# A change to a kernel

A Trainium2 kernel in Tile. Each change is traced through the code before it is run; then its result is given, and at the end why.

## The inputs

From the reference program:

~~~python
kernel_name = 'mk_gps_d2_gnn_r16_1d46fa'
~~~

The reference program's inputs, by name, type and shape:

~~~text
x: float32 [3125, 256]
src: int32 [100000]
dst: int32 [100000]
L0_gnn_W_ae: float32 [256, 512]
L0_gnn_b_ae: float32 [512]
L0_gnn_W1: float32 [512, 512]
L0_gnn_b1: float32 [512]
L0_gnn_W2: float32 [512, 256]
L0_gnn_b2: float32 [256]
L0_mix_Wq: float32 [256, 256]
L0_mix_Wkv: float32 [512, 256]
L0_mix_Wproj: float32 [256, 256]
L0_mix_bproj: float32 [256]
L0_ffn_W_gat: float32 [256, 16]
L0_ffn_att_src: float32 [4, 4]
L0_ffn_att_dst: float32 [4, 4]
L0_ffn_b_gat: float32 [16]
L0_ffn_ln_gamma: float32 [16]
L0_ffn_ln_beta: float32 [16]
L0_ffn_W1: float32 [4, 256, 512]
L0_ffn_b1: float32 [4, 512]
L0_ffn_W2: float32 [4, 512, 256]
L0_ffn_b2: float32 [4, 256]
L0_ffn_edge_index: int32 [2, 65536]
L1_gnn_W1: float32 [256, 256]
L1_gnn_W2: float32 [256, 256]
L1_mix_Wqkv: float32 [768, 256]
L1_mix_bqkv: float32 [768]
L1_mix_Wproj: float32 [256, 256]
L1_mix_bproj: float32 [256]
L1_mix_temperature: float32 [1, 8, 1, 1]
L1_ffn_Wr: float32 [256, 8]
L1_ffn_br: float32 [8]
L1_ffn_W1: float32 [8, 256, 256]
L1_ffn_b1: float32 [8, 256]
L1_ffn_g1: float32 [8, 256]
L1_ffn_be1: float32 [8, 256]
L1_ffn_m1: float32 [8, 256]
L1_ffn_v1: float32 [8, 256]
L1_ffn_W2: float32 [8, 256, 256]
L1_ffn_b2: float32 [8, 256]
L1_ffn_g2: float32 [8, 256]
L1_ffn_be2: float32 [8, 256]
L1_ffn_m2: float32 [8, 256]
L1_ffn_v2: float32 [8, 256]
L1_ffn_Wo: float32 [8, 256, 256]
L1_ffn_bo: float32 [8, 256]
~~~

## The kernel

This version passes the check below. Parts that the changes do not touch are left out, as marked.

~~~python
from contextlib import ExitStack
import concourse.bass as bass
import concourse.tile as tile
from concourse import mybir
from concourse._compat import with_exitstack
F32 = mybir.dt.float32
BF16 = mybir.dt.bfloat16
F32R = mybir.dt.float32r
I32 = mybir.dt.int32
AF = mybir.ActivationFunctionType
OP = mybir.AluOpType
AX = mybir.AxisListType
PSUM = bass.MemoryType.PSUM
DRAM = bass.MemoryType.DRAM
P = 128
N = 3125
C = 256
NT = 25
# ... lines 19 to 25 left out
SEG = 391
# ... lines 27 to 32 left out
HEADS, HD = 8, 32
W33 = HD + 1
LEFT, RIGHT = (0, 4), (5, 13)
# ... lines 36 to 39 left out
FAMILIES = [
# ... lines 41 to 46 left out
COLS = 782
# ... lines 48 to 51 left out
CHUNKS = [list(range(t, min(t + 4, NT))) for t in range(0, NT, 4)]
# ... lines 53 to 75 left out
def tile_gps_layers(ctx: ExitStack, tc: tile.TileContext, a: dict, out: bass.AP):
    nc = tc.nc
    PE, DVE, ACT, POOL = nc.tensor, nc.vector, nc.scalar, nc.gpsimd
    def pool(name, bufs=1, **kw):
        if kw.get("space") != DRAM:
            kw.setdefault("reuse_waits", "tile")
        return tc.tile_pool(name=name, bufs=bufs, **kw)
# ... lines 83 to 86 left out
    def row(name):
        at, w = ROW_AT[name]
        return rows[:, at:at + w]
    def col(name):
        at, w = COL_AT[name]
# ... lines 92 to 98 left out
    dinv = keep.tile([P, NT], F32, name="dinv")
    def load_w(p, name, k, queue=nc.scalar):
# ... lines 101 to 122 left out
    def layernorm(p, xs, act=False):
        n = len(xs)
        mv = p.tile([P, 4, 2], F32, name="ln_mv")
        for i, xt in enumerate(xs):
            st = p.tile([P, 6], F32, name="ln_st")
            DVE.bn_stats(st, xt)
            DVE.bn_aggr(mv[:, i, :], st)
        v = p.tile([P, 4], F32, name="ln_v")
        DVE.tensor_scalar(v[:, :n], mv[:, :n, 1], 1e-5, None, op0=OP.add)
        rs = p.tile([P, 4], F32, name="ln_rs")
        rsqrt_v(p, rs[:, :n], v[:, :n], [P, n], "ln")
        xn = p.tile([P, 4, C], F32, name="ln_xn")
        if act:
            off = p.tile([P, 4], F32, name="ln_off")
            DVE.scalar_tensor_tensor(off[:, :n], mv[:, :n, 0], -1.0, rs[:, :n], op0=OP.mult, op1=OP.mult)
        for i, xt in enumerate(xs):
            if act:
                ACT.activation(xn[:, i, :], xt, AF.Identity, scale=rs[:, i:i + 1], bias=off[:, i:i + 1])
                continue
            DVE.tensor_scalar(
                xn[:, i, :], xt, mv[:, i, 0:1], rs[:, i:i + 1], op0=OP.subtract, op1=OP.mult
            )
        return xn
# ... lines 146 to 155 left out
    def row_of(ps, tag, dst, src, w=P):
# ... lines 157 to 162 left out
    xn_dram = dram.tile([NT, P, C], F32, name="xn_dram")
# ... lines 164 to 167 left out
    ks = dram.tile([P * COLS + P * 32, 1], F32, name="ks")
# ... lines 169 to 183 left out
    def turns(work, n):
        for _ in range(n):
            next(work, None)
# ... lines 187 to 190 left out
    def tables(p, ps, families):
        _, tiles, nb = windows_of(families)
# ... lines 193 to 195 left out
        at = 0
        POOL.memset(end, 0)
        for b, w, room, n in families:
            e = at + n * room
            POOL.iota(
                tab[:, at:e].rearrange("p (n k) -> p n k", k=room), pattern=[[32 * w, n], [1, room]],
                base=32 * b, channel_multiplier=0,
            )
            POOL.iota(
                end[:, at:e].rearrange("p (n k) -> p n k", k=room)[:, :, room - 1], pattern=[[w, n]], base=b + w,
                channel_multiplier=0,
            )
            at = e
        POOL.iota(tab[:, at:], pattern=[[0, nt - at]], base=0, channel_multiplier=0)
        nd_i = p.tile([2 * nb, P], I32, name="b_nd_i")
# ... lines 211 to 215 left out
        DVE.tensor_scalar(base, tab, float(NT), None, op0=OP.mult)
# ... lines 217 to 220 left out
        tc_i = p.tile([P, nb], I32, name="b_tc")
        DVE.tensor_copy(tc_i, cp[:, :nb])
        kc_i = p.tile([P, nb], I32, name="b_kc")
# ... lines 224 to 228 left out
        DVE.tensor_scalar(kcol, kc_i, float(P), None, op0=OP.mult)
        behind = p.tile([P, nb], F32, name="b_behind")
        DVE.tensor_scalar(behind, cp[:, nb:2 * nb], float(NPAD), None, op0=OP.mult)
        yield base, thr, kcol, behind
    def firsts(p, ps, key, seg):
        n = key.shape[1] // seg
        fp = ps.tile([P, 512], F32, name="b_fp", tag="b")
        for s in range(n):
            PE.transpose(fp[:, s * P:(s + 1) * P], key[:, s * seg:s * seg + 1].to_broadcast([P, P]), ident)
        first = p.tile([P, n * P], F32, name="b_first")
        ACT.copy(first, fp[:, :n * P])
        return first
    def find(p, p3, name, bufs, first, seg, thr, n, kd):
        nf = first.shape[1]
        junk = p.tile([P, max(nf, seg)], BF16, name="b_junk")
        less = p.tile([P, n], F32, name="b_less" + name)
        DVE.tensor_scalar(less, thr, -1.0, 1.0, op0=OP.mult, op1=OP.add)
        r = p.tile([P, n], F32, name="b_r" + name)
        ri = p.tile([P, n], I32, name="b_ri" + name)
        c = p.tile([P, n], F32, name="b_c" + name)
        rows_ = {}
        for j0 in range(0, n + 5, 5):
            if j0 < n:
                s = slice(j0, j0 + 5)
                for j in range(j0, j0 + 5):
                    ACT.activation(
                        junk[:, :nf], first, AF.Sign, bias=less[:, j:j + 1], accum_out=r[:, j:j + 1]
                    )
                DVE.tensor_scalar(r[:, s], r[:, s], -0.5, 0.5 * nf - 1.0, op0=OP.mult, op1=OP.add)
                DVE.tensor_scalar(r[:, s], r[:, s], 0.0, float(seg), op0=OP.max, op1=OP.mult)
                DVE.tensor_copy(ri[:, s], r[:, s])
                for j in range(j0, j0 + 5):
                    rows_[j] = p3.tile([P, seg], F32, name="b_rows", tag="rows", bufs=bufs)
                    nc.gpsimd.indirect_dma_start(
                        out=rows_[j], out_offset=None, in_=kd,
                        in_offset=bass.IndirectOffsetOnAxis(ap=ri[:, j:j + 1], axis=0),
                    )
            if j0:
                for j in range(j0 - 5, j0):
                    ACT.activation(
                        junk[:, :seg], rows_[j], AF.Sign, bias=less[:, j:j + 1], accum_out=c[:, j:j + 1]
                    )
            yield
        DVE.tensor_scalar(c, c, -0.5, 0.5 * seg, op0=OP.mult, op1=OP.add)
        DVE.tensor_add(c, c, r)
        return c
    def gather(p, p3, c, kcol, kd, nb):
        DVE.tensor_add(c, c, kcol)
        ci = p.tile([P, nb], I32, name="b_ci")
        DVE.tensor_copy(ci, c)
        got = []
        for j in range(nb):
            t = p3.tile([P, P + 1], F32, name="b_got", bufs=nb)
# ... lines 282 to 284 left out
            got.append(t)
        return got
    def over(p, got, behind, dst):
        short = p.tile([P, len(got)], F32, name="b_short")
        for j, t in enumerate(got):
            DVE.tensor_tensor(short[:, j:j + 1], t[:, P:], behind[:, j:j + 1], op=OP.is_lt)
        DVE.tensor_reduce(dst, short, AX.X, OP.max)
    def halves(p3, ps, got, base, lo, hi, tag="rows"):
        nb = len(got)
        for j0 in range(0, nb, 4):
# ... lines 295 to 297 left out
            for i, j in enumerate(js):
                PE.transpose(gp_[:, i * P:(i + 1) * P], got[j][:, :P], ident)
            ki = p3.tile([P, 512], I32, name="b_ki", tag=tag, bufs=4)
            DVE.tensor_copy(ki[:, :w], gp_[:, :w])
            hi_i = p3.tile([P, 512], I32, name="b_hi_i", tag=tag, bufs=4)
# ... lines 303 to 306 left out
            DVE.tensor_copy(lo[:, s], ki[:, :w])
            yield
            DVE.tensor_sub(hi[:, s], hi_i[:, :w], base[:, s])
            yield
    def summed(families):
        windows, _, _ = windows_of(families)
        wi, ranges = 0, []
        while wi < len(windows):
            d0, n, top = windows[wi][0], 0, 1
            while wi < len(windows) and n + windows[wi][1] <= 20:
                top = max(top, windows[wi][2])
                n += windows[wi][1]
                wi += 1
            if top > 1:
                if ranges and ranges[-1][1] == d0:
                    ranges[-1][1] = d0 + n
                else:
                    ranges.append([d0, d0 + n])
        return ranges
    def products(p2, ps, families, lo, hi, done, group=16, sums=None):
        windows, tiles, nb = windows_of(families)
        hot = {}
        def one_hot(m):
            s = slice(group * m, group * m + group)
            wide = NT * max(w for _, w, _ in tiles[s])
            u = p2.tile([P, group // 2, P, 2], BF16, name="b_ul")
            DVE.tensor_tensor(
                u, lo[:, s].rearrange("p (m j) -> p m j", j=2)[:, :, None, :].to_broadcast([P, group // 2, P, 2]),
# ... lines 335 to 337 left out
            DVE.tensor_tensor(
                v[:, :, :wide, :],
                hi[:, s].rearrange("p (m j) -> p m j", j=2)[:, :, None, :].to_broadcast([P, group // 2, wide, 2]),
# ... lines 341 to 343 left out
        at, wi = 0, 0
        stage = None
        sums = iter([sums[:, i:i + 1] for i in range(sums.shape[1])]) if sums is not None else None
        while wi < len(windows):
# ... lines 348 to 350 left out
            while wi < len(windows) and n + windows[wi][1] <= 20:
                _, w, room = windows[wi]
                top = max(top, room)
                for k in range(room):
                    m, i = divmod(at, group)
# ... lines 356 to 364 left out
                    at += 1
# ... lines 366 to 368 left out
            while lo_d < end_d:
# ... lines 370 to 381 left out
                else:
                    ACT.copy(dst, src)
                if e == t * P + r_:
                    DVE.tensor_add(stage[:r_, t, :r_], stage[:r_, t, :r_], ident_b[:r_, :r_])
                    if r_ < P:
# ... lines 387 to 396 stand in the diff
        DVE.memset(di, N)
        DVE.memset(nxt, N)
        for t, name, queue in ((di, "dst", nc.sync), (si, "src", nc.scalar)):
            for r0, r1 in ((0, 112), (112, full)):
                queue.dma_start(t[r0:r1], a[name][r0 * COLS:r1 * COLS].rearrange("(p c) -> p c", c=COLS))
            queue.dma_start(t[full:full + 1, :rest], a[name][full * COLS:E0].rearrange("(p c) -> p c", p=1))
        with nc.allow_non_contiguous_dma(reason="the first of each row"):
            nc.scalar.dma_start(
                nxt[:full], bass.AP(tensor=a["dst"].tensor, offset=a["dst"].offset + COLS, ap=[[COLS, full], [1, 1]])
            )
        tabs = tables(p, ps, FAMILIES)
        next(tabs)
# ... lines 409 to 440 stand in the diff
        PE.matmul(dp[:, :NT], sh[:, 1], begin[:, 1:], start=False, stop=True)
        deg = p.tile([P, NT], F32, name="b_deg")
        DVE.tensor_sub(deg, dp[:, :NT], c)
        DVE.tensor_scalar(deg, deg, 1.0, 1.0, op0=OP.add, op1=OP.max)
# ... lines 445 to 458 stand in the diff
                    wide, key, float(d * NPAD), ones[:, 0:1].to_broadcast([P, COLS]), op0=OP.is_lt, op1=OP.mult,
                    accum_out=found[:, 3 + 2 * i + q:4 + 2 * i + q],
                )
        up = ps.tile([P, 512], F32, name="b_up", tag="b")
        PE.matmul(up[0:1, :3 + 2 * len(ranges)], ones[:, 0:1], found, start=True, stop=True)
        DVE.tensor_reduce(want[:, 1:2], up[0:1, 0:3], AX.X, OP.add)
        DVE.memset(want[:, 0:1], 0.0)
        for i in range(len(ranges)):
            DVE.tensor_add(want[:, 0:1], want[:, 0:1], up[0:1, 4 + 2 * i:5 + 2 * i])
            DVE.tensor_sub(want[:, 0:1], want[:, 0:1], up[0:1, 3 + 2 * i:4 + 2 * i])
    def groups_of(families, ts, group=16):
        windows, _, _ = windows_of(families)
        room = lambda d: sum(k for b, _, k in windows if b < d)
        return -(-room(ts[-1] * P + rows_of(ts[-1])) // group) - -(-room(ts[0] * P) // group)
    def count0(p2, ps, lo, hi, want, made):
# ... lines 474 to 479 left out
        yield from products(p2, ps, FAMILIES, lo, hi, done, 16, sums)
# ... lines 481 to 485 left out
        DVE.tensor_tensor(no, tp[0:1, 0:1], want[:, 0:1], op=OP.not_equal)
        DVE.tensor_add(no, no, want[:, 1:2])
        DVE.tensor_scalar(wrong_i, no, 0.0, None, op0=OP.is_gt)
    def sort1(p, p3, ps, out_):
        part = p.tile([P, 8], I32, name="s_part")
# ... lines 491 to 498 left out
        ei = [p3.tile([P, COLS1], I32, name="s_ei", tag="rows", bufs=4) for _ in range(2)]
# ... lines 500 to 504 left out
        cur = p3.tile([P, COLS1], F32, name="s_key", tag="rows", bufs=4)
# ... lines 506 to 508 left out
        def at(t, off, *dims):
            return bass.AP(tensor=t.tensor, offset=t.offset + off, ap=[t.ap[0], *[list(d) for d in dims]])
        def stage(src, q):
            new = p3.tile([P, COLS1], F32, name="s_key", tag="rows", bufs=4)
# ... lines 513 to 516 left out
        for m in range(1, 10):
            size = 1 << m
            half, n = size // 2, COLS1 // size
            new = p3.tile([P, COLS1], F32, name="s_key", tag="rows", bufs=4)
            up, down = [[size, n], [1, half]], [[size, n], [-1, half]]
            DVE.tensor_tensor(at(new, 0, *up), at(cur, 0, *up), at(cur, size - 1, *down), op=OP.min)
            DVE.tensor_tensor(at(new, size - 1, *down), at(cur, 0, *up), at(cur, size - 1, *down), op=OP.max)
# ... lines 524 to 530 left out
        for m in range(10, 17):
            flip = p3.tile([P, COLS1], F32, name="s_key", tag="rows", bufs=4)
            DVE.tensor_scalar(flip, cur, turn[:, m - 9:m - 8], None, op0=OP.mult)
            for _ in range(6):
# ... lines 535 to 539 left out
            cur = p3.tile([P, COLS1], F32, name="s_key", tag="rows", bufs=4)
# ... lines 541 to 546 left out
            for _ in range(m - 8):
# ... lines 548 to 552 left out
            cur = p3.tile([P, COLS1], F32, name="s_key", tag="rows", bufs=4)
# ... lines 554 to 560 left out
    def locate1(p, p3, ps, lo, hi):
        key = p.tile([P, COLS1], F32, name="b1_key")
        yield from sort1(p, p3, ps, key)
        nc.sync.dma_start(ks1[0:E1, :].rearrange("(p c) o -> p (c o)", p=P), key)
# ... lines 565 to 570 left out
        base, thr, kcol, behind = next(tabs)
        nb = thr.shape[1]
        first = firsts(p, ps, key, COLS1)
        c = yield from find(p, p3, "g", 4, first, COLS1, thr, nb, ks1)
        got = gather(p, p3, c, kcol, ks1, nb)
        for _ in range(6):
            yield
        over(p, got, behind, bad1)
        yield
        yield from halves(p3, ps, got, base, lo, hi)
    def count1(p2, ps, lo, hi):
        def done(t, stage):
            nc.sync.dma_start(cols1[t], stage)
        yield from products(p2, ps, FAMILIES1, lo, hi, done)
    def split(hs, t, src, by=None):
        if by is None:
            ACT.copy(hs[:, t, 0], src)
            DVE.tensor_sub(hs[:, t, 1], src, hs[:, t, 0])
        else:
            ACT.activation(hs[:, t, 0], src, AF.Copy, scale=by)
            DVE.scalar_tensor_tensor(hs[:, t, 1], src, by, hs[:, t, 0], op0=OP.mult, op1=OP.subtract)
    def feeder(p, hs, src, by=None):
        loaded = {}
        def load(k):
            loaded[k] = p.tile([P, 5, C], F32, name="xs_n", bufs=2)
            nc.sync.dma_start(loaded[k], src[k:k + 5].rearrange("t p c -> p t c"))
        def put(k):
            if k < NT:
                split(hs, k, loaded[k - k % 5][:, k % 5], None if by is None else by[:, k:k + 1])
        def ahead(k):
            put(k + 2)
            if k % 5 == 3 and k + 7 < NT:
                load(k + 7)
        load(0)
        load(5)
        for k in range(2):
            put(k)
        return ahead
# ... lines 609 to 611 left out
    def counter(edge, edge_w, ps_key):
# ... lines 613 to 624 left out
        dump_i = edge.tile([P, G], I32, name="dump_i")
# ... lines 626 to 628 left out
        def keys(name, major, major_max, minor, minor_max, ncols):
            key = edge.tile([P, ncols], F32, name="key" + name)
            DVE.tensor_scalar(key, major, float(major_max), float(PITCH), op0=OP.min, op1=OP.mult)
            DVE.scalar_tensor_tensor(key, minor, float(minor_max), key, op0=OP.min, op1=OP.add)
            kd = edge.tile([P, ncols], F32, name="kd" + name)
            DVE.tensor_sub(
                kd.rearrange("p (b g) -> p b g", g=G), key.rearrange("p (b g) -> p b g", g=G),
                dump[:, None, :].to_broadcast([P, ncols // G, G]),
            )
            return key, kd
# ... lines 639 to 675 left out
        def of_layers():
            si = edge.tile([P, COLS0], I32, name="si")
            di = edge.tile([P, COLS0], I32, name="di")
# ... lines 679 to 732 left out
    def conv_columns(p, psa, hs, ts, fast, gen, before=None):
# ... lines 734 to 736 left out
        for _ in range(NT):
            k, at = next(gen if fast else rest)
# ... lines 739 to 751 left out
    def conv_rows(p, psa, hs, ts, fast, gen, before=None):
# ... lines 753 to 755 left out
        for _ in range(NT):
            k, at = next(gen if fast else rest)
# ... lines 758 to 779 left out
    def first_rows(cw, ps, acc, ts, w_m, w_g2, dst, to=None, new=None):
# ... lines 781 to 809 left out
    def gat_rows(gx, ps, ts, xc, w_gat, xT, hg, a_s, a_d):
        xn = layernorm(gx, [xc[:, i] for i in range(len(ts))])
# ... lines 812 to 827 left out
    def general0(w_gat, xT, hg, a_s, a_d):
        with pool("edge") as edge, pool("edge_w", bufs=3) as edge_w:
            with pool("ps_key", space=PSUM) as ps_key:
                di, work = counter(edge, edge_w, ps_key)[0]()
                for _ in work:
                    pass
            with pool("deg") as mp, pool("deg_w", bufs=2) as mw, pool("ps_d", space=PSUM) as ps:
                lo_i = mp.tile([P, COLS0], I32, name="lo_i")
                hi_i = mp.tile([P, COLS0], I32, name="hi_i")
                DVE.tensor_scalar(hi_i, di, N, None, op0=OP.min)
                DVE.tensor_scalar(lo_i, hi_i, P - 1, None, op0=OP.bitwise_and)
                DVE.tensor_scalar(hi_i, hi_i, 7, None, op0=OP.logical_shift_right)
                lo = mp.tile([P, COLS0], BF16, name="lo")
                DVE.tensor_copy(lo, lo_i)
                hi = mp.tile([P, COLS0], BF16, name="hi")
                DVE.tensor_copy(hi, hi_i)
                upto_i = mp.tile([P, P], I32, name="upto_i")
# ... lines 845 to 848 left out
                for b in range(COLS0 // G):
                    s = slice(b * G, (b + 1) * G)
                    oh_lo = mw.tile([P, G, P], BF16, name="oh_lo")
                    DVE.tensor_tensor(
                        oh_lo, lo[:, s, None].to_broadcast([P, G, P]), upto[:, None, :].to_broadcast([P, G, P]),
                        op=OP.is_equal,
                    )
                    oh_hi = mw.tile([P, G, NT], BF16, name="oh_hi")
                    DVE.tensor_tensor(
                        oh_hi, hi[:, s, None].to_broadcast([P, G, NT]),
# ... lines 859 to 867 left out
                rsqrt(mp, dinv, deg, [P, NT], "deg")
        with pool("gen") as sp, pool("gen_a", bufs=2) as ca, pool("gen_w") as cw, pool("ps_gc", space=PSUM) as psc, \
# ... lines 870 to 874 left out
            with pool("gen_1") as s1:
                hs = s1.tile([P, NT, C], F32, name="hs1_f")
                nc.sync.dma_start(hs, xn_dram.rearrange("t p c -> p t c"))
                for t in range(NT):
                    DVE.tensor_scalar(hs[:, t, :], hs[:, t, :], dinv[:, t:t + 1], None, op0=OP.mult)
                for ts in CHUNKS:
                    acc = conv_columns(ca, psc, hs, ts, False, None)
                    for _ in first_rows(cw, ps, acc, ts, w_m, w_g2, [hs2[:, t] for t in ts]):
                        pass
            for ts in CHUNKS:
                n = len(ts)
                xc = ca.tile([P, 4, C], F32, name="xc")
# ... lines 887 to 890 left out
                for _ in gat_rows(cw, ps, ts, xc, w_gat, xT, hg, a_s, a_d):
                    pass
# ... lines 893 to 905 left out
    def gate(gt, o, ts):
# ... lines 907 to 909 left out
        def over(t, w):
            return t[:, None, :].to_broadcast([P, n, w])
        def along(t, w):
            return t[:, :, None].to_broadcast([P, n, w])
        DVE.tensor_add(o, o, over(row("b_gat"), 16))
# ... lines 915 to 926 left out
        DVE.tensor_mul(o, o, over(row("gamma"), 16))
        DVE.tensor_add(o, o, over(row("beta"), 16))
# ... lines 929 to 949 left out
    def hidden(p, ps, xT, ts, w1, e, got):
# ... lines 951 to 962 left out
        got[e] = hT
# ... lines 964 to 973 left out
        xc = p.tile([P, 4, C], F32, name="xc_b")
# ... lines 975 to 988 left out
    def moe0(mo, mb, ps, psw, tag, xT, w1, w2, b2):
        before, ahead = None, {}
        for ts in CHUNKS + [None]:
            got = {}
            xc = bring(mb, xb_dram, before) if before else None
            def step(ts=ts, before=before, old=ahead, got=got, xc=xc):
                for e in range(NE0):
                    if ts:
                        yield from hidden(mo, ps, xT, ts, w1, e, got)
# ... lines 998 to 1000 left out
                            yield
                    if before:
                        yield from gated(ps, before, w2, e, old[e], xc)
                if before:
                    take(x_dram, before, xc)
# ... lines 1006 to 1012 stand in the diff
        part = fp.tile([P, NT], F32, name="part")
        for k in range(NT):
            DVE.memset(part[:, k:k + 1], 0.5 if signed[k] else 1.0)
        place = fp.tile([P, 40], I32, name="place")
        POOL.iota(place.rearrange("p (h c) -> p h c", c=10), pattern=[[32, 4], [1, 10]], base=0, channel_multiplier=-1)
# ... lines 1018 to 1028 left out
        hib = hi[:, None, :].to_broadcast([P, NT, 4])
        def sources(ts):
# ... lines 1031 to 1052 left out
            for k in ts:
                if not signed[k]:
# ... lines 1055 to 1063 left out
        for c, ts in enumerate(CHUNKS):
            n, c0, w = len(ts), ts[0] * P, len(ts) * P
            step = next(moe)
            if not c:
                turns(step, 4)
# ... lines 1069 to 1073 left out
            for k, at in blocks(fw, c0, w, cols1):
                at = at[:, :n]
# ... lines 1076 to 1079 left out
                if signed[k]:
# ... lines 1081 to 1085 left out
                    DVE.tensor_mul(pos[:, :, :n], pos[:, :, :n], at[:, None].to_broadcast([P, 4, n, P]))
                else:
                    for h in range(4):
                        DVE.scalar_tensor_tensor(
                            pos[:, h, :n], drow[:, h, :w].rearrange("p (t d) -> p t d", d=P), nas[:, k, h:h + 1],
                            at, op0=OP.is_gt, op1=OP.mult,
                        )
                PE.matmul(by_a[:, :w], by_all[:, k].rearrange("p h c -> p (h c)"), at, **st)
                for h in range(4):
                    PE.matmul(by_s[32 * h:32 * h + 32, :w], by_sign[:, k, h, :], pos[:, h, :n], **st)
                turns(step, 2 if c else k % 2)
            for _ in step:
                pass
            if not c:
                behind()
# ... lines 1101 to 1128 left out
    def gates_general(gp, hg, a_s, a_d):
        with pool("edge") as edge, pool("edge_w", bufs=3) as edge_w, pool("ps_key", space=PSUM) as ps_key:
            for _ in counter(edge, edge_w, ps_key)[1]():
                pass
# ... lines 1133 to 1222 left out
    want = keep.tile([1, 2], F32, name="want")
    right = {"side": "right"}
    graphs = ExitStack()
    bp = graphs.enter_context(pool("graphs", **right))
    _, _, nb0 = windows_of(FAMILIES)
    w_m = bp.tile([P, 2, 512], F32, name="w_m")
    upto_i = bp.tile([P, WMAX], I32, name="upto_i")
# ... lines 1230 to 1232 left out
    lo_b = bp.tile([P, nb0 * P], BF16, name="lo_b")
    hi_b = bp.tile([P, nb0 * P], BF16, name="hi_b")
    kp2 = graphs.enter_context(pool("count", bufs=2, **right))
    ps_b = ExitStack()
    psb = ps_b.enter_context(pool("ps_b", bufs=3, space=PSUM, **right))
    mix = ExitStack()
    mp = mix.enter_context(pool("mix"))
    psm = mix.enter_context(pool("ps_a", bufs=3, space=PSUM))
# ... lines 1241 to 1243 left out
        xc = p.tile([P, 4, C], F32, name="x_in")
# ... lines 1245 to 1256 left out
        ACT.activation(m, in_, AF.Exp)
        ACT.activation(out_, in_, AF.Relu)
        DVE.scalar_tensor_tensor(out_, m, 1.0, out_, op0=OP.min, op1=OP.add)
    made = []
    counts = count0(kp2, psb, lo_b, hi_b, want, made)
# ... lines 1262 to 1271 stand in the diff
        nc.scalar.dma_start(cols, a["cols"])
        wq = load_w(mp, "m0_wq", 2)
        wpr = load_w(mp, "m0_wproj", 2)
        ctx_ps = [psa.tile([P, 512], F32, name=f"ctx{g}") for g in range(2)]
# ... lines 1276 to 1282 stand in the diff
            to_columns(psm, "a", xn, ts, xT[:, :, c0:c0 + len(ts) * P])
            for t in ts:
                kvp = psm.tile([P, 512], F32, name="kvp", tag="a")
                for k in range(2):
                    PE.matmul(kvp, xT[:, k, t * P:(t + 1) * P], wkv[:, k, :], start=k == 0, stop=k == 1)
                kt = mw.tile([P, C], F32, name="kt")
                elu1(mw, kt, kvp[:, :C], [P, C])
                vt = mw.tile([P, 2, 129], F32, name="vt")
# ... lines 1291 to 1295 left out
                        ctx_ps[g][:, :129], kt[:r, g * P:(g + 1) * P], vt[:r, g, :],
                        start=t == 0, stop=t == NT - 1,
                    )
        DVE.memset(ctx_sb, 0.0)
        for g in range(2):
            for h in range(4):
# ... lines 1302 to 1309 stand in the diff
        yield
        w_aeT = gp.tile([P, 4, C], F32, name="w_aeT")
        for j in range(4):
            p = ps.tile([P, 512], F32, name="wt", tag="a")
            for k in range(2):
                PE.transpose(p[:, k * P:(k + 1) * P], w_ae[:, k, j * P:(j + 1) * P], ident)
# ... lines 1316 to 1334 left out
        DVE.tensor_sub(add, add, sp)
        for k in range(2):
            DVE.scalar_tensor_tensor(w_m[:, k, :], add, 1.0 / C, w_m[:, k, :], op0=OP.mult, op1=OP.add)
        nc.sync.dma_start(w_dram, w_m)
    convs = ExitStack()
    hp_ = convs.enter_context(pool("conv", **right))
    xp = convs.enter_context(pool("conv_x", **right))
    hs = hp_.tile([P, NT, 2, C], F32R, name="hs")
# ... lines 1343 to 1348 stand in the diff
            c0, w = ts[0] * P, len(ts) * P
            xc = load_x(mw, ts)
            POOL.tensor_add(
                xc[:, :len(ts)], xc[:, :len(ts)], row("m0_bproj")[:, None, :].to_broadcast([P, len(ts), C])
            )
            qT = mw.tile([P, 2, 512], F32, name="qT", bufs=1)
            for g in range(2):
                turns(counts, 1)
                turns(merging, 1)
                qp = psm.tile([P, 512], F32, name="qp", tag="a")
                for k in range(2):
                    PE.matmul(
                        qp[:, :w], wq[:, k, g * P:(g + 1) * P], xT[:, k, c0:c0 + w],
                        start=k == 0, stop=k == 1,
# ... lines 1363 to 1368 stand in the diff
                    PE.matmul(
                        op_[:, g * 132:(g + 1) * 132], qT[:, g, i * P:(i + 1) * P], ctx_sb[:, g, :],
                        start=True, stop=True,
                    )
                ov = op_[:, :264].rearrange("p (g c) -> p g c", g=2)
                den = mw.tile([P, 2, 4], F32, name="den")
                DVE.tensor_scalar(den, ov[:, :, 128:132], 1e-6, None, op0=OP.max)
                DVE.reciprocal(den, den)
                at = mw.tile([P, C], F32, name="at")
                DVE.tensor_mul(
                    at.rearrange("p (g h d) -> p g h d", g=2, h=4),
                    ov[:, :, :128].rearrange("p g (h d) -> p g h d", h=4),
                    den[:, :, :, None].to_broadcast([P, 2, 4, HD]),
                )
                ty = psy.tile([P, 2, C], F32, name="ty")
                for k in range(2):
                    PE.transpose(ty[:, 0, k * P:(k + 1) * P], at[:, k * P:(k + 1) * P], ident)
                aT = mw.tile([P, C], F32, name="aT")
# ... lines 1387 to 1390 left out
                if ts[0] >= 8:
                    turns(fed, 2)
            nc.sync.dma_start(xa_dram[ts[0]:ts[0] + len(ts)].rearrange("t p c -> p t c"), xc[:, :len(ts)])
        for _ in merging:
            pass
    counted(3)
    mix.close()
    with pool("conv_1", **right) as cw, pool("conv_a1", bufs=2) as ca, pool("ps_c1", space=PSUM) as psc, pool("ps_cw", bufs=2, space=PSUM) as ps, \
# ... lines 1399 to 1401 left out
        sort = locate1(sp, sp, pss, lo_b, hi_b)
        rest = iter(())
        for c, ts in enumerate(CHUNKS):
            n = len(ts)
            def before(k):
                turns(fed, 1)
                turns(rest, 1)
                if c + 1 < len(CHUNKS):
                    if k < PACE:
                        turns(counts, ahead * (k + 1) // PACE - ahead * k // PACE)
                    elif k == PACE:
                        counted(CHUNKS[c + 1][-1])
                elif k == 0:
                    for _ in counts:
                        pass
                turns(sort, SORT[c] * (k + 1) // 4 - SORT[c] * k // 4)
            if c + 1 < len(CHUNKS):
                ahead = 2 * groups_of(FAMILIES, CHUNKS[c + 1])
            acc = conv_columns(ca, psc, hs, ts, True, gen, before)
            for _ in rest:
                pass
            new = cw.tile([P, 4, C], F32, name="new", bufs=2)
            rest = first_rows(cw, ps, acc, ts, w_m, w_g2, [new[:, i] for i in range(n)], hs_dram, new)
            turns(rest, 1)
        for _ in rest:
            pass
        for _ in sort:
            pass
    ps_b.close()
    gat = ExitStack()
    gp = gat.enter_context(pool("gat"))
    psg = gat.enter_context(pool("ps_gx", bufs=2, space=PSUM))
# ... lines 1434 to 1437 left out
    hi = gp.tile([P, 4], F32, name="hi")
# ... lines 1439 to 1442 left out
    gx = last.enter_context(pool("gat_x"))
    with pool("conv_a2", bufs=2, **right) as ca, pool("conv_2", **right) as cw, \
            pool("ps_c2", space=PSUM) as psc, pool("ps_b1", bufs=2, space=PSUM) as psb:
        feed = feeder(xp, hs, hs_dram)
        gen = wide_blocks(ca)
        counts = count1(kp2, psb, lo_b, hi_b)
        gat_work = iter(())
        for ts in CHUNKS:
            n = len(ts)
            def before(k):
                if ts is CHUNKS[0]:
                    feed(k)
                turns(counts, 1)
                if k % 3 == 2:
                    turns(gat_work, 1)
            xc = gx.tile([P, 4, C], F32, name="xc", bufs=2)
            nc.sync.dma_start(xc[:, :n], xa_dram[ts[0]:ts[0] + n].rearrange("t p c -> p t c"))
            acc = conv_rows(ca, psc, hs, ts, True, gen, before)
            for _ in gat_work:
                pass
# ... lines 1463 to 1465 left out
        for _ in counts:
            pass
    convs.close()
    graphs.close()
    def general():
        with pool("gat") as gp:
# ... lines 1472 to 1477 left out
            with pool("moe", bufs=5) as mo, pool("moe_w") as ep, pool("moe_b", bufs=2) as mb, \
                    pool("ps_e", bufs=2, space=PSUM) as ps:
                for step in moe0(mo, mb, ps, ps, "w", xT, load_e1(ep), *load_e2(ep)):
                    for _ in step:
                        pass
        layer1(False, project())
    with pool("moe", bufs=5, **right) as mo, pool("moe_w", **right) as ep, pool("moe_b", bufs=2, **right) as mb, \
            pool("ps_f", bufs=2, space=PSUM) as psf:
        moe = moe0(mo, mb, psf, psg, "g", xT, w1, *load_e2(ep))
        for _ in gat_work:
            pass
# ... lines 1489 to 1498 left out
        DVE.tensor_copy(hi, tp[:, :4])
        DVE.tensor_add(far, tp[:, 4:8], hi)
# ... lines 1501 to 1510 left out
        with pool("gat_f") as fp, pool("gat_fw", bufs=2) as fw:
            gates_fast(fp, fw, psf, psg, hg, a_s, a_d, hi, moe, whether)
        for step in moe:
            for _ in step:
                pass
    gat.close()
    q_dram = [dram.tile([TURN, HEADS, len(ts) * P], F32, name=f"q_dram{ts[0]}") for ts in CHUNKS]
    VK = W33 + WIDE
    vk_dram = dram.tile([NT, P, HEADS, VK], F32, name="vk_dram")
    S2 = float(HD) ** 0.5
    vsum = keep.tile([P, HEADS, HD], F32, name="vsum")
    def project():
        POOL.memset(vsum, 0.0)
        with pool("proj") as pp, pool("proj_w", bufs=2) as cw, pool("ps_pr", bufs=2, space=PSUM) as ps:
# ... lines 1525 to 1529 left out
            tq = pp.tile([P, HEADS], F32, name="tq")
            DVE.tensor_scalar(tq, row("temp"), S2, None, op0=OP.mult)
            for ts in CHUNKS:
# ... lines 1533 to 1536 left out
                xn = layernorm(cw, [xc[:, i] for i in range(n)], True)
                xT = cw.tile([P, 2, 512], F32, name="xT")
                to_columns(ps, "t", xn, ts, xT)
# ... lines 1540 to 1542 left out
                vk = cw.tile([P, 4, HEADS, VK], F32, name="vk")
# ... lines 1544 to 1594 left out
    def shifted(t, *dims):
        return bass.AP(tensor=t.tensor, offset=t.offset, ap=[list(d) for d in dims])
    stored = []
    def experts1():
        with pool("ffn", **right) as fp, pool("ffn_w", bufs=2, **right) as fw, pool("ps_f", bufs=3, space=PSUM) as ps, \
# ... lines 1600 to 1617 left out
            def prepare(ts, got):
                n = len(ts)
                xc = fw.tile([P, 4, C], F32, name="xc", bufs=3)
                nc.sync.dma_start(xc[:, :n], x_dram[ts[0]:ts[0] + n].rearrange("t p c -> p t c"))
                xn = layernorm(fw, [xc[:, i] for i in range(n)])
                yield
                xT = fw.tile([P, 2, 512], F32, name="xT")
                to_columns(psp, "p", xn, ts, xT)
# ... lines 1626 to 1647 left out
                got[:] = xT, gate, xc
# ... lines 1649 to 1654 left out
            got = []
            first = prepare(chunks[0], got)
            next(first)
# ... lines 1658 to 1660 left out
            for _ in first:
                pass
            for c, ts in enumerate(chunks):
                xT, gate, xc = got
                w = sum(rows_of(t) for t in ts)
                got = []
                ahead = prepare(chunks[c + 1], got) if c + 1 < len(chunks) else iter(())
                for e in range(NE1):
                    h = xT
                    for layer in range(2):
                        hn = fw.tile([P, 2, 512], F32, name=f"h{layer}")
                        for f in range(2):
# ... lines 1673 to 1678 left out
                            at = 2 * e + f
                            ACT.activation(
                                hn[:, f, :w], hp[:, :w], AF.Relu,
                                bias=bn[layer][1][:, at:at + 1], scale=bn[layer][0][:, at:at + 1],
                            )
                        h = hn
                    if e:
                        turns(ahead, 2)
# ... lines 1687 to 1696 left out
                for _ in ahead:
                    pass
# ... lines 1699 to 1708 left out
    def layer1(fast, rest):
        with pool("l1", **right) as lp:
# ... lines 1711 to 1719 left out
            for h in range(4):
                DVE.memset(sel[h * HD:(h + 1) * HD, h * HD:(h + 1) * HD], 1.0)
            def key_sums(qw, psq, ps):
                for g in range(2):
# ... lines 1724 to 1726 left out
                    for h in range(4):
                        PE.matmul(
                            vacc[h * HD:(h + 1) * HD, 0:1], vsum[:, 4 * g + h, :], ones[:, 0:1], start=True, stop=True
                        )
                    DVE.tensor_scalar(vs[:, g:g + 1], vacc[:, 0:1], float(HD) / N, None, op0=OP.mult)
                    for t in range(NT):
# ... lines 1733 to 1741 left out
                        kk = qw.tile([P, NP, 4, HD], F32, name="kk")
                        for m in range(4):
                            lo, hi = k[:, :, LEFT[m % 2]:], k[:, :, RIGHT[m // 2]:]
                            DVE.tensor_mul(
                                kk[:r, 4 * m:4 * m + 4], shifted(lo, lo.ap[0], [1, 4], lo.ap[1], [1, HD]),
                                shifted(hi, hi.ap[0], [2, 4], hi.ap[1], [1, HD]),
# ... lines 1748 to 1750 left out
                        ACT.activation(kk[:r, NP - 1], k[:, :, :HD], AF.Square)
                        for c, (m0, m1) in enumerate(((0, 8), (8, NP))):
                            for h in range(4):
                                PE.matmul(
                                    acc[c][h * HD:(h + 1) * HD, :(m1 - m0) * HD], vk[:r, h, 1:W33], kk[:r, m0:m1, h, :], **st
                                )
                        for h in range(4):
                            PE.matmul(lacc[h * HD:(h + 1) * HD, :W33 + HD], k[:, h, :HD], vk[:r, h, :W33 + HD], **st)
                        yield
                    kvs = qw.tile([P, 4, HD, 4], F32, name="kvs", bufs=1)
                    for c in range(2):
                        for q in range(2):
                            ACT.activation(
                                kvs[:, 2 * c + q].rearrange("p e i -> p i e"),
                                acc[c][:, q * P:(q + 1) * P].rearrange("p (i e) -> p i e", e=HD), AF.Copy, scale=1.0 / N,
# ... lines 1766 to 1768 left out
                    ksq = qw.tile([P, HD], F32, name="ksq", bufs=1)
                    ACT.activation(ksq, acc[1][:, 8 * HD:9 * HD], AF.Copy, scale=0.5 / N)
# ... lines 1771 to 1774 left out
                    sqt = qw.tile([P, HD], F32, name="sqt", bufs=1)
                    DVE.transpose(sqt, ksq)
                    for h in range(4):
                        s = slice(h * HD, (h + 1) * HD)
                        DVE.tensor_copy(diag[s, g, 0, s], sqt[s])
                        DVE.tensor_scalar(diag[s, g, 1, s], lacc[s, 1:W33], S2 / N, None, op0=OP.mult)
                        DVE.tensor_scalar(diag[s, g, 2, s], lacc[s, W33:W33 + HD], 0.5 / N, None, op0=OP.mult)
                    DVE.tensor_scalar(ksum[:, g:g + 1], lacc[:, 0:1], S2 / N, None, op0=OP.mult)
                    yield
            def queries(qw, pst, ps, ts, xc):
# ... lines 1785 to 1796 stand in the diff
                    acc = pst.tile([P, 512], F32, name="tt")
                    gq = pst.tile([P, 512], F32, name="gq")
                    PE.matmul(gq[:, :w], diag[:, g, 2, :], q0[:, :w], start=True, stop=True)
                    ns = qw.tile([P, 512], F32, name="ns", bufs=1)
                    DVE.scalar_tensor_tensor(ns[:, :w], gq[:, :w], ksum[:, g:g + 1], q0[:, :w], op0=OP.add, op1=OP.mult)
                    ACT.activation(ns[:, :w], ns[:, :w], AF.Copy, bias=1.0)
                    sq = qw.tile([P, 512], F32, name="sq", bufs=1)
                    ACT.activation(sq[:, :w], q0[:, :w], AF.Square)
                    PE.matmul(acc[:, :w], diag[:, g, 0, :], sq[:, :w], start=True, stop=False)
                    PE.matmul(acc[:, :w], diag[:, g, 1, :], q0[:, :w], start=False, stop=False)
                    yield
                    for m in range(4):
# ... lines 1809 to 1816 left out
                        for h in range(4):
                            s = slice(h * HD, (h + 1) * HD)
# ... lines 1819 to 1831 left out
            def layer1_middle(fast, rest):
                with pool("mid", **right) as ch, pool("mid_a", bufs=2, **right) as ca:
                    ahead = None
                    if fast:
                        hs = ch.tile([P, NT, 2, C], F32R, name="hs")
                    else:
                        hs = ch.tile([P, NT, C], F32, name="hs_f")
                        hs4 = ch.tile([P, NT, C], F32, name="hs4")
                    if fast:
                        ahead = feeder(ca, hs, hs_dram)
                        gen = wide_blocks(ca)
                    for _ in rest:
                        pass
                    def before(k):
                        if first and ahead:
                            ahead(k)
                        turns(work, 1)
                    with pool("mid_1", bufs=2, **right) as cw, pool("ps_c1", space=PSUM) as psc, \
                            pool("ps_cw1", bufs=2, space=PSUM) as ps, pool("ps_q1", space=PSUM) as psq:
                        work = key_sums(cw, psq, ps)
                        if not fast:
                            gen = None
                            nc.sync.dma_start(hs, hs_dram.rearrange("t p c -> p t c"))
                        for ts in CHUNKS:
                            first = ts is CHUNKS[0]
                            n, w = len(ts), len(ts) * P
                            dinv_row = cw.tile([P, 512], F32, name="dinv_row")
                            row_of(ps, "a", dinv_row[:, :w], [dinv[:, t:t + 1] for t in ts])
                            acc = conv_columns(ca, psc, hs, ts, fast, gen, before)
# ... lines 1861 to 1866 left out
                            for i, t in enumerate(ts):
# ... lines 1868 to 1873 left out
                                ACT.activation(dst, hp[:, :C], AF.Copy, scale=dinv[:, t:t + 1])
                            if fast:
                                nc.sync.dma_start(hs_dram[ts[0]:ts[0] + n].rearrange("t p c -> p t c"), new[:, :n])
                        for _ in work:
                            pass
                    with pool("mid_2", **right) as cw, pool("ps_c2", space=PSUM) as psc, \
                            pool("ps_cw2", bufs=2, space=PSUM) as ps, pool("ps_q2", space=PSUM) as pst:
                        if fast:
                            ahead = feeder(ca, hs, hs_dram)
                        else:
                            hs = hs4
                        gen = wide_blocks(ca) if fast else None
                        for ts in CHUNKS:
                            first = ts is CHUNKS[0]
                            n = len(ts)
                            tiles = x_dram[ts[0]:ts[0] + n].rearrange("t p c -> p t c")
                            xc = cw.tile([P, 4, C], F32, name="xc", bufs=2)
                            nc.sync.dma_start(xc[:, :n], tiles)
                            work = queries(cw, pst, ps, ts, xc)
                            acc = conv_rows(ca, psc, hs, ts, fast, gen, before)
                            for _ in work:
                                pass
# ... lines 1896 to 1902 left out
    turns(maps, len(CHUNKS) - 1)
# ... lines 1904 to 1907 left out
def _laid_out(i):
# ... lines 1909 to 1930 left out
    got = {k: np.ascontiguousarray(f[v]) for k, v in plain.items()}
    got |= {k: np.ascontiguousarray(f[v].T) for k, v in turned.items()}
    got["rows"] = np.concatenate([f[rows[k]].reshape(1, -1) for k, _ in ROWS], axis=1)
    got["cols"] = np.ascontiguousarray(
        np.concatenate([f[columns[k]].reshape(-1, P) for k, _ in COLUMNS], axis=0).T
    )
    return got
def kernel(**inputs):
    import concourse.bacc as _bacc
    from concourse.bass_utils import run_bass_kernel_spmd as _run
# ... lines 1941 to 1950 left out
~~~

## The check

Each version is built for the chip and then run in the instruction-level simulator with its race detector on. The run must end, and the outputs must be finite and agree with the reference within bounds. A version can fail by a data race, a semaphore race, a deadlock, NaN or inf, wrong values, a read of memory that it has not written, or a refusal by the build. The simulator fills memory that was never written with NaN and refuses most reads of bytes that still belong to an earlier tile. Tile gives a tile its slot at its first write; tiles of one tag take their slots in the order in which the code first writes them, while other ready work may be reordered; a deadlock over slots is found when the kernel is built. The race detector takes semaphore waits and drains, with what follows from them, as order. Queue order serves between TensorE's matmuls and transposes, except in the row-tile case below; on another engine it does not order a compute instruction's write after an earlier compute instruction's read, whatever the distance. It also counts as data races, when nothing orders them, two engines on one PSUM bank and 32-partition quadrant, reads included; two matmuls from different row tiles of one tiling mode into one bank and quadrant; and two Pool instructions in which different Q7 cores both read or both write the same 16 partitions, the cores being counted from each operand's start partition. A wait on an engine's compute instruction covers its earlier compute instructions. Most reads of SBUF or PSUM bytes last written under another tensor's name are refused, padding included.

## Change 1, to the kernel above

~~~diff
--- before.py
+++ after.py
@@ -387,10 +387,10 @@
                         DVE.memset(stage[:, :, r_:], 0.0)
                     done(t, stage)
                 lo_d = e
-    def locate0(p, p3, ps, lo, hi, state):
+    def locate0(p, p3, pd, ps, lo, hi, state):
         si = p.tile([P, COLS], I32, name="b_si")
-        di = p.tile([P, COLS], I32, name="b_di")
-        nxt = p.tile([P, 1], I32, name="b_nxt")
+        di = pd.tile([P, COLS], I32, name="b_di")
+        nxt = pd.tile([P, 1], I32, name="b_nxt")
         full = E0 // COLS
         rest = E0 - full * COLS
         DVE.memset(si, 0)
@@ -409,32 +409,34 @@
         yield
         DVE.tensor_scalar(di, di, N, None, op0=OP.min)
         DVE.tensor_scalar(si, si, N - 1, None, op0=OP.min)
-        key = p.tile([P, COLS], F32, name="b_key")
+        key = pd.tile([P, COLS], F32, name="b_key")
         DVE.scalar_tensor_tensor(key, di, float(NPAD), si, op0=OP.mult, op1=OP.add)
         nc.sync.dma_start(ks[0:P * COLS, :].rearrange("(p c) o -> p (c o)", p=P), key)
         end = p.tile([P, 32], F32, name="b_end")
         DVE.memset(end, float(N * NPAD))
         nc.sync.dma_start(ks[P * COLS:, :].rearrange("(p c) o -> p (c o)", p=P), end)
-        first = firsts(p, ps, key, SEG)
+        first = firsts(pd, ps, key, SEG)
         base, thr, kcol, behind = next(tabs)
         nb = thr.shape[1]
         c = yield from find(p, p3, "w", 10, first, SEG, thr, nb, ks)
         got = gather(p, p3, c, kcol, ks, nb)
         yield
-        thr_i = p.tile([P, NT], I32, name="b_thr_i")
+        thr_i = pd.tile([P, NT], I32, name="b_thr_i")
         POOL.iota(thr_i, pattern=[[P, NT]], base=0, channel_multiplier=1)
-        thr_n = p.tile([P, NT], F32, name="b_thr_n")
+        thr_n = pd.tile([P, NT], F32, name="b_thr_n")
         DVE.tensor_scalar(thr_n, thr_i, float(N), float(NPAD), op0=OP.min, op1=OP.mult)
         yield from halves(p3, ps, got, base, lo, hi, "halves")
-        state[:] = first, thr_n, di, nxt, key, got, behind
+        found = pd.tile([P, 3 + 2 * len(summed(FAMILIES))], F32, name="b_found")
+        over(p, got, behind, found[:, 2:3])
+        state[:] = first, thr_n, di, nxt, key, found
     def degrees0(p, p3, ps, want, state):
-        first, thr_n, di, nxt, key, got, behind = state
+        first, thr_n, di, nxt, key, found = state
         begin = p.tile([P, NT + 1], F32, name="b_begin")
         DVE.memset(begin[:, NT:], 0.0)
         sh = p.tile([P, 2, P], F32, name="b_sh")
         DVE.tensor_scalar(sh[:, 0], steps, -1.0, None, op0=OP.is_equal)
         DVE.tensor_scalar(sh[:, 1], steps, float(P - 1), None, op0=OP.is_equal)
-        c = yield from find(p, p3, "n", 10, first, SEG, thr_n, NT, ks)
+        c = yield from find(p, p3, "n", 6, first, SEG, thr_n, NT, ks)
         DVE.tensor_copy(begin[:, :NT], c)
         dp = ps.tile([P, 512], F32, name="b_dp", tag="b")
         PE.matmul(dp[:, :NT], sh[:, 0], c, start=True, stop=False)
@@ -445,14 +447,12 @@
         rsqrt(p, dinv, deg, [P, NT], "deg")
         yield
         ranges = summed(FAMILIES)
-        found = p.tile([P, 3 + 2 * len(ranges)], F32, name="b_found")
         wide = p.tile([P, COLS], BF16, name="b_wide")
         DVE.tensor_scalar(nxt, nxt, N, None, op0=OP.min)
         DVE.scalar_tensor_tensor(
             wide[:, :COLS - 1], di[:, 1:], 0.0, di[:, :COLS - 1], op0=OP.add, op1=OP.is_lt, accum_out=found[:, 0:1]
         )
         DVE.tensor_tensor(found[:, 1:2], nxt, di[:, COLS - 1:], op=OP.is_lt)
-        over(p, got, behind, found[:, 2:3])
         for i, ends in enumerate(ranges):
             for q, d in enumerate(ends):
                 DVE.scalar_tensor_tensor(
@@ -1006,7 +1006,7 @@
             yield step()
             before, ahead = ts, got
     def gates_fast(fp, fw, ps, ps1, hg, a_s, a_d, hi, moe, behind):
-        signed = [k % 8 not in (1, 4, 6) for k in range(NT)]
+        signed = [k % 4 != 1 for k in range(NT)]
         by_sign = fp.tile([P, NT, 4, 32], BF16, name="by_sign")
         DVE.memset(by_sign, 0.0)
         by_all = fp.tile([P, NT, 4, 32], BF16, name="by_all")
@@ -1262,10 +1262,11 @@
     def counted(t):
         while len(made) <= t and next(counts, 0) is None:
             pass
+    wd = mix.enter_context(pool("degrees"))
     with pool("where", **right) as wp, pool("where_w", **right) as wp3, pool("kv") as kp, \
             pool("kv_w", bufs=2) as mw, pool("ps_acc", space=PSUM) as psa:
         found_ = []
-        work = locate0(wp, wp3, psb, lo_b, hi_b, found_)
+        work = locate0(wp, wp3, wd, psb, lo_b, hi_b, found_)
         turns(work, 1)
         wkv = load_w(kp, "m0_wkv", 2)
         nc.scalar.dma_start(rows, a["rows"].to_broadcast([P, N_ROWS]))
@@ -1276,7 +1277,9 @@
         for ts in CHUNKS:
             xc = load_x(mw, ts)
             turns(work, 4)
-            xn = layernorm(mw, [xc[:, i, :] for i in range(len(ts))], True)
+            if ts[0] >= 12:
+                turns(counts, 4)
+            xn = layernorm(mw, [xc[:, i, :] for i in range(len(ts))], ts[0] >= 12)
             ACT.activation(xc[:, :len(ts)], xn[:, :len(ts)], AF.Copy, bias=1.0)
             nc.sync.dma_start(xn_dram[ts[0]:ts[0] + len(ts)].rearrange("t p c -> p t c"), xc[:, :len(ts)])
             c0 = ts[0] * P
@@ -1302,8 +1305,8 @@
                 s = slice(h * HD, (h + 1) * HD)
                 DVE.tensor_copy(ctx_sb[s, g, s], ctx_ps[g][s, s])
                 DVE.tensor_copy(ctx_sb[s, g, 128 + h:129 + h], ctx_ps[g][s, 128:129])
-        for _ in degrees0(wp, wp3, psb, want, found_):
-            turns(counts, 3)
+        for _ in work:
+            pass
     def merged(gp, ps):
         w_ae = load_w(gp, "g0_wae", 2, nc.gpsimd)
         w_g1 = load_w(gp, "g0_w1", 4, nc.gpsimd)
@@ -1343,6 +1346,7 @@
     feed = feeder(xp, hs, xn_dram, dinv)
     fed = (feed(k) for k in range(NT))
     with pool("merge") as gm, pool("mix_w", bufs=2) as mw, pool("ps_y", bufs=2, space=PSUM) as psy:
+        degrees = degrees0(wd, wd, psb, want, found_)
         merging = merged(gm, psm)
         turns(merging, 1)
         for ts in CHUNKS:
@@ -1363,6 +1367,7 @@
                     )
                 elu1(mw, qT[:, g, :w], qp[:, :w], [P, w])
             for i, t in enumerate(ts):
+                turns(degrees, 1)
                 turns(counts, 1)
                 op_ = psm.tile([P, 512], F32, name="op_", tag="a")
                 for g in range(2):
@@ -1785,12 +1790,13 @@
                 n, c0, w = len(ts), ts[0] * P, len(ts) * P
                 oT = qw.tile([P, 2, 512], F32, name="oT", bufs=1)
                 for g in range(2):
+                    queue = nc.gpsimd if ts[0] else nc.sync
                     qc = q_dram[ts[0] // 4][:, 4 * g:4 * g + 4]
                     q0 = qw.tile([P, 512], F32, name="q0", bufs=2)
-                    nc.gpsimd.dma_start(q0[:, :w], qc[:HD].rearrange("j h w -> h j w"))
+                    queue.dma_start(q0[:, :w], qc[:HD].rearrange("j h w -> h j w"))
                     def four(name, bufs, at, by):
                         t = qw.tile([P, 4 * 512], F32, name=name, bufs=bufs)[:, :4 * w]
-                        nc.gpsimd.dma_start(t, shifted(qc[at:], [HEADS * w, HD], [by * HEADS * w, 4], [1, 4 * w]))
+                        queue.dma_start(t, shifted(qc[at:], [HEADS * w, HD], [by * HEADS * w, 4], [1, 4 * w]))
                         return t
                     left = [four("left", 4, at, 1) for at in LEFT]
                     right = [four("right", 3, at, 2) for at in RIGHT]
~~~

### Trace

1. The diff, hunk by hunk.
   - `locate0` gains `pd`. `di`, `nxt`, `key`, `first`, `thr_i`, `thr_n` and `found` move to it.
   - `over(...)` moves from `degrees0` into `locate0`. `state` now carries `found` in place of `got, behind`.
   - `degrees0` takes `find` with 6 row buffers instead of 10.
   - `gates_fast`: `signed` becomes `k % 4 != 1`.
   - A pool `wd` named "degrees" is entered on `mix`, and `locate0` receives it.
   - The kv loop adds `turns(counts, 4)` for `ts[0] >= 12`, and the layernorm's ACT form is limited to those chunks.
   - The drain `for _ in degrees0(...)` at the end of the "where" block becomes `for _ in work: pass`.
   - In the "merge" block, `degrees = degrees0(wd, wd, psb, want, found_)` is created, and `turns(degrees, 1)` runs once per tile.
   - `queries`: chunk 0's loads go to `nc.sync`, the rest stay on `nc.gpsimd`.

2. Lifetimes of the moved state. After the change `degrees0` runs once `wp` and `wp3` are closed. It unpacks `first, thr_n, di, nxt, key, found`, and all six now come from `pd`, which is `wd`. `wd` lives on `mix` until `mix.close()`, after the merge block. `got` and `behind` stay in the closed pools, but `over(p, got, behind, found[:, 2:3])` reads them inside `locate0`, which `for _ in work` drains before the block ends. `ks` is DRAM. No stale tile is reached here.

3. Columns of `found`. Its width is `3 + 2 * len(summed(FAMILIES))`, and `degrees0` computes `ranges = summed(FAMILIES)` from the same constant. Column 2 is written by `over`, 0 and 1 by the two `is_lt` operations, and 3 onward by the loop over `ranges`. The matmul reads `:3 + 2 * len(ranges)`, all of them written. This closes.

4. Does `degrees0` finish? `find` with n = 25 loops j0 = 0, 5, ..., 25, so it yields 6 times. The yield after `rsqrt` is the 7th, and the 8th call runs to the end. `turns(degrees, 1)` is called for 25 tiles, so the generator ends at the eighth tile (t = 7). `state` is unpacked at the first call, after `state[:] =` has run. `want` is thus written within chunk 1.

5. Row slots in `find`. With bufs=6, each trip writes 5 new `rows` and then has the previous 5 read. At j0 = 5, rows 5 to 9 are requested with rows 0 to 4 still unread: row 5 takes the sixth slot, and row 6 needs slot 0.
   Slot 0 is freed by the ACT read of row 0, which is traced after the gathers of that trip. Does this form a cycle? The ACT read of row 0 reads only row 0 and `less`. The trip's index operations use `r[:, 5:10]`, produced by ACT operations ahead of the reads. The gather of row 6 waits on the ACT read of row 0, and that read does not depend on the gather of row 6. `g` already runs with bufs=4 in the same shape. No cycle follows from the printed lines.

6. Who writes `dinv`, and when? `dinv = keep.tile([P, NT], F32, name="dinv")` only names the tile. The printed writers are `rsqrt(p, dinv, deg, [P, NT], "deg")` in `degrees0`, and the one in `general0`, the fallback.
   Before the change, `degrees0` was drained at the end of the "where" block. After it, that `rsqrt` is traced on the seventh call of `degrees`, at tile t = 6 of the merge block.

7. Who reads `dinv` first? `feed = feeder(xp, hs, xn_dram, dinv)` stands as context just before the merge block, hence before `degrees` is even created. Is `feeder` lazy? Its body has no `yield`; it returns `ahead`. The call therefore executes `load(0)`, `load(5)` and then `for k in range(2): put(k)`.
   `put(0)` calls `split(hs, 0, loaded[0][:, 0], by[:, 0:1])` with `by` = `dinv`. `split` then issues `ACT.activation(hs[:, t, 0], src, AF.Copy, scale=by)` and a DVE `scalar_tensor_tensor` with the same scalar. `put(1)` does the same with column 1.
   These reads are traced while no printed line has written `dinv`.

8. Could Tile move the write ahead? Dependencies follow program order: the later `rsqrt` becomes a write after these reads and must wait for them, so no schedule makes them see it. The lazy part, `fed = (feed(k) for k in range(NT))`, is safe: it is first turned at `ts[0] >= 8`, after tile 6 has written `dinv`. Only the two eager `put` calls are exposed. Some lines around the pool setup are left out, but nothing printed gives `dinv` an earlier value. The finding is a read of memory that was never written.

9. The early `turns(counts, 4)`. Before it at chunk 3, `work` has had 1 + 4 × 4 = 17 calls. `FAMILIES` is left out, so `nb` is not known and the exact half columns written by then cannot be counted. Four steps read a few groups of 16 columns, while each finished `halves` trip writes up to 512. This is a possible weak point with no proven fault.

10. `signed`. The unsigned k are now 1, 5, 9, 13, 17, 21. `part` takes 0.5 or 1.0 from the same list, and both loops test `signed[k]`, so the sources and the main loop agree. The left-out lines 1031 to 1063 are not judged.

11. `queries`. `queue` is `nc.sync` only when `ts[0]` is 0. These are plain F32 copies, which the Trainium skill allows on either kind of queue. `q_dram` and the tiles `left` and `right` are Tile tiles, so their dependencies are generated. This closes.

12. Layernorm. With `act` false, DVE applies subtract and mult using `mv` and `rs` columns, a form already used elsewhere. The `off` tile is skipped. This closes.

13. Space. `wd` adds about 3.1 KB each for `di` and `key`, 6 × 1564 = 9384 bytes of rows, and small tiles. The total beside `conv`, `count` and `mix` cannot be formed from the printed lines.

14. Weighing. The read of `dinv[:, 0:2]` by the eager `put` calls, ahead of any printed write, holds on every schedule. It comes before any effect on numbers. If the simulator let it pass, the bytes would be NaN, but a refused read of unwritten memory is met first. The slot and space questions stay merely possible. The forecast is a failure by a read of memory never written.

Verdict before the run: it reads memory that it has not written, or goes out of bounds (chance of passing: 5 in 100).

### Result

The version read memory that it had not written, or went out of bounds.

~~~text
RuntimeError: Attempt to read data for sbuf tensor dinv_68 (id: 11) accessed memory that's uninitialized
~~~

## Trying a fix

Steps 7 and 8 found this fault: the `dinv_68` of the message is the tile `dinv`, read as `by` by the two eager `put` calls of `feeder`. The repair must delay `feeder` until `fed` is first turned, at tile 8, after the `rsqrt` of tile 6.

~~~diff
--- before.py
+++ after.py
@@ -1344,6 +1344,9 @@
     xp = convs.enter_context(pool("conv_x", **right))
     hs = hp_.tile([P, NT, 2, C], F32R, name="hs")
-    feed = feeder(xp, hs, xn_dram, dinv)
-    fed = (feed(k) for k in range(NT))
+    def feeding():
+        feed = feeder(xp, hs, xn_dram, dinv)
+        for k in range(NT):
+            yield feed(k)
+    fed = feeding()
     with pool("merge") as gm, pool("mix_w", bufs=2) as mw, pool("ps_y", bufs=2, space=PSUM) as psy:
         degrees = degrees0(wd, wd, psb, want, found_)
~~~

The first `turns(fed, 2)` comes at tile 8, two tiles after the seventh call of `degrees` writes `dinv`. The loads and both early `put` calls move there; 17 tiles give 34 turns for 25 steps, so `hs` is complete before the convolution. No pool grows. The early `turns(counts, 4)` could still outrun the columns that `halves` wrote, and the six row slots could still bind, but both seem less likely than a pass. Chance of passing: 83 in 100.

The patched version passed the check.

The run confirms that the patched version passes; it was not run on a chip. The patch cures the fault: `dinv` is written at tile 6 and first read by `put` at tile 8. It gives up the early `load(0)`, `load(5)` and first two splits. The try's "must" is too strict: the rule asks only that both early `put` calls be traced after the `rsqrt` of tile 6, and the two loads, which do not read `dinv`, could have stayed early. The change's other hunks passed only together, so none is proven alone. No other printed place needs mending.

## Why change 1 failed

The deciding rule, that a version can fail by a read of memory that it has not written, is the check's. That these reads come first follows from the code, since Tile keeps a write behind the reads traced before it. Before the change, draining `degrees0` at the end of the "where" block protected them.

A chip would be harmed, by the code (not run): tiles 0 and 1 of `hs` would be scaled by leftover bytes, and no printed line splits them again for this convolution.

The trace in hindsight. Steps 7 and 8 decided it, and the counts that they rest on in steps 4 and 6 hold: six `find` yields, the `rsqrt` on the seventh call, the end on the eighth.

Step 5 found no cycle over the six `rows` slots, and the question that step 14 left open is settled for the build and the simulator, because the patched version keeps them. The same holds for the early `turns(counts, 4)` of step 9, the `signed` pattern of step 10 and the space of step 13. Step 9 rested on the left-out `FAMILIES`, step 10 partly on left-out lines, and step 13 formed no total.

To carry over. When a producer is turned from a drained loop into a generator stepped later, list every consumer between the old place and the new. Check whether each helper runs at the call or only at its first `next`: a plain function that returns a closure may already read.
